# A change to a kernel

A Trainium2 kernel in raw Bass for eight cores. Each change is traced through the code before it is run; then its result is given, and at the end why.

## The inputs

From the reference program:

~~~python
kernel_name = 'mk_prb_d1_jaxref_4096_41db02'
def setup_inputs(seed: int = 0):
    np.random.seed(seed)
    _w = jnp.asarray
    def _L0_attn_setup():
        import math
        import jax, jax.numpy as jnp
        import numpy as np
        IN_F, OUT_F, HID = (4096, 4096, 4096)
        WINDOW, STRIPES = (6, 3)
        def make_sparse_mask(n_in=IN_F, n_out=OUT_F, window=WINDOW, stripes=STRIPES):
            m = np.zeros((n_in, n_out), dtype=np.float32)
            stride = int(math.sqrt(n_in))
            for k in range(stripes):
                ps = stride * k
                for i in range(0, n_in, window):
                    m[ps + i:ps + i + window, i:i + window] = 1.0
            mb = m.astype(bool)
            return jnp.asarray((mb | mb.T).astype(np.float32))
        key = jax.random.key(seed)
        k1, k2, k3, k4 = jax.random.split(key, 4)
        scale = 1.0 / math.sqrt(IN_F)
        x = jax.random.normal(k1, (8, 768, IN_F), dtype=jnp.float32)
        w1 = jax.random.normal(k2, (HID, IN_F), dtype=jnp.float32) * scale
        w2 = jax.random.normal(k3, (OUT_F, HID), dtype=jnp.float32) * scale
        b2 = jax.random.normal(k4, (OUT_F,), dtype=jnp.float32) * scale
        return {'x': x, 'w1': w1, 'w2': w2, 'b2': b2, 'sparse_mask': make_sparse_mask()}
    _L0_attn_in = _L0_attn_setup()
    def _L0_ffn_setup():
        import jax, jax.numpy as jnp
        import numpy as np
        HIDDEN = 4096
        SPARSITY_RATIO = 0.1
        BLOCK_SIZE = max(1, int(HIDDEN * SPARSITY_RATIO * 2))
        def _block_diag_mask(h: int, block_size: int) -> jnp.ndarray:
            idx = jnp.arange(h) // block_size
            return idx[:, None] == idx[None, :]
        key = jax.random.key(seed)
        kx, kw = jax.random.split(key)
        x = jax.random.normal(kx, (8, 2048, HIDDEN), dtype=jnp.float32)
        mask = _block_diag_mask(HIDDEN, BLOCK_SIZE)
        eye = jnp.eye(HIDDEN, dtype=jnp.float32)
        W = eye + 0.1 * jax.random.normal(kw, (HIDDEN, HIDDEN), dtype=jnp.float32)
        W = W * mask.astype(jnp.float32) + eye * (~mask).astype(jnp.float32)
        return {'x': x, 'W': W, 'mask': mask}
    _L0_ffn_in = _L0_ffn_setup()
    _d = {
        "L0_attn_x": _L0_attn_in["x"],
        "L0_attn_w1": _L0_attn_in["w1"],
        "L0_attn_w2": _L0_attn_in["w2"],
        "L0_attn_b2": _L0_attn_in["b2"],
        "L0_attn_sparse_mask": _L0_attn_in["sparse_mask"],
        "L0_ffn_W": _L0_ffn_in["W"],
        "L0_ffn_mask": _L0_ffn_in["mask"],
    }
    _x0 = _d["L0_attn_x"]
    _d["L0_attn_x"] = jax.random.normal(jax.random.fold_in(jax.random.key(seed), 1), (2, 4096, 4096), dtype=_x0.dtype)
    del _x0
    return _d
~~~

## The kernel

This version passes the check below.

~~~python
import numpy as np
import concourse.bass as bass
import concourse.mybir as mybir
from concourse.bass_utils import run_bass_kernel_spmd
from contextlib import ExitStack
F32 = mybir.dt.float32
BF16 = mybir.dt.bfloat16
U8 = mybir.dt.uint8
AF = mybir.ActivationFunctionType
ALU = mybir.AluOpType
AX = mybir.AxisListType
NT = 8192
D = 4096
TS = 512
SC = 32
RC = 64
EPS = 1e-5
NB = 8
EARLY = 6
XS = 8
NQ = 8
NGR = RC // 4
UB = 7
NEGM, EX2E, MSQ, VAR, SD, RSTD, NMR, TOT = 0, 4, 8, 12, 16, 20, 24, 28
def build_program():
    nc = bass.Bass("TRN2", target_bir_lowering=False)
    x_in = nc.dram_tensor("x_in", [RC, 128, D], F32, kind="ExternalInput").ap()
    xres_in = nc.dram_tensor("xres_in", [NT, TS], F32, kind="ExternalInput").ap()
    w1_in = nc.dram_tensor("w1_in", [NB, NQ, 128, 2048], F32, kind="ExternalInput").ap()
    w2_in = nc.dram_tensor("w2_in", [NQ, 128, 2048], F32, kind="ExternalInput").ap()
    b2_in = nc.dram_tensor("b2_in", [128, TS], F32, kind="ExternalInput").ap()
    sm_in = nc.dram_tensor("sm_in", [D, TS], F32, kind="ExternalInput").ap()
    W_in = nc.dram_tensor("W_in", [NQ, 128, 2048], F32, kind="ExternalInput").ap()
    fm_in = nc.dram_tensor("fm_in", [NQ, 128, 2048], U8, kind="ExternalInput").ap()
    perm_in = nc.dram_tensor("perm_in", [128, 128], F32, kind="ExternalInput").ap()
    diag_in = nc.dram_tensor("diag_in", [128, 96], F32, kind="ExternalInput").ap()
    out_t = nc.dram_tensor("out_t", [NT, TS], F32, kind="ExternalOutput").ap()
    with ExitStack() as es:
        E = es.enter_context
        Ab = E(nc.sbuf_tensor("Ab", [128, SC * TS], BF16))
        WmT = E(nc.sbuf_tensor("WmT", [128, SC * TS], BF16))
        w2T = E(nc.sbuf_tensor("w2T", [128, SC * TS], BF16))
        w1r = E(nc.sbuf_tensor("w1r", [128, 8 * 2048], BF16))
        xi = E(nc.sbuf_tensor("xi", [128, 2 * D], BF16))
        aux = E(nc.sbuf_tensor("aux", [128, 6 * TS], F32))
        acc = E(nc.sbuf_tensor("acc", [128, TS], F32))
        csA = E(nc.sbuf_tensor("csA", [128, TS], F32))
        csW = E(nc.sbuf_tensor("csW", [128, TS], F32))
        b2B = E(nc.sbuf_tensor("b2B", [128, TS], F32))
        ta = E(nc.sbuf_tensor("ta", [128, 2 * TS], F32))
        Tq = E(nc.sbuf_tensor("Tq", [128, 1024], F32))
        S = E(nc.sbuf_tensor("S", [128, 1024], F32))
        yb = E(nc.sbuf_tensor("yb", [128, 6 * TS], F32))
        tb = E(nc.sbuf_tensor("tb", [128, 2 * TS], F32))
        tv = E(nc.sbuf_tensor("tv", [128, 2 * TS], F32))
        perm = E(nc.sbuf_tensor("perm", [128, 128], BF16))
        diag = E(nc.sbuf_tensor("diag", [128, 96], F32))
        ones = E(nc.sbuf_tensor("ones", [128, 128], F32))
        onesb = E(nc.sbuf_tensor("onesb", [128, 128], BF16))
        R = E(nc.sbuf_tensor("R", [128, 32], F32))
        Rr = E(nc.sbuf_tensor("Rr", [128, 32], F32))
        R3 = E(nc.sbuf_tensor("R3", [128, 96], BF16))
        Pd = E(nc.sbuf_tensor("Pd", [128, 96], F32))
        stt = E(nc.sbuf_tensor("stt", [128, 3 * 36], F32))
        ps = [E(nc.psum_tensor(f"ps{i}", [128, 512], F32)) for i in range(8)]
        allsems = []
        def sem(name):
            s = E(nc.semaphore("sm_" + name))
            allsems.append(s)
            return s
        c_ld = [sem(f"c_ld{i}") for i in range(3)]
        w2_ld = [sem(f"w2_ld{i}") for i in range(8)]
        w1_ld = [sem(f"w1_ld{i}") for i in range(8)]
        sm_ld = [sem(f"sm_ld{i}") for i in range(6)]
        x_half = sem("x_half")
        x_ld = [sem(f"x_ld{i}") for i in range(XS)]
        W_ld = [sem(f"W_ld{i}") for i in range(3)]
        fm_ld = [sem(f"fm_ld{i}") for i in range(3)]
        xr_ld = [sem(f"xr_ld{i}") for i in range(6)]
        stored = [sem(f"stored{i}") for i in range(6)]
        w1_used = sem("w1_used")
        a_mm = sem("a_mm")
        unit_mm = sem("unit_mm")
        sumw_mm = sem("sumw_mm")
        small_mm = sem("small_mm")
        a_ev = sem("a_ev")
        acc_op = sem("acc_op")
        ones_set = sem("ones_set")
        x_sum = sem("x_sum")
        xsq_read = sem("xsq_read")
        chain = sem("chain")
        r3_set = sem("r3_set")
        var_set = sem("var_set")
        st_set = sem("st_set")
        y_ev = sem("y_ev")
        f_ev = sem("f_ev")
        small_ev = sem("small_ev")
        x_sq = sem("x_sq")
        y_raw = sem("y_raw")
        sumw_ev = sem("sumw_ev")
        sd_set = sem("sd_set")
        prep_a = sem("prep_a")
        prep_b = sem("prep_b")
        prep_v = sem("prep_v")
        gelu_done = sem("gelu_done")
        w_mask = sem("w_mask")
        u_a = sem("u_a")
        u_op = sem("u_op")
        pre_v = sem("pre_v")
        pre_g = sem("pre_g")
        nums = [s.num for s in allsems]
        assert max(nums) - min(nums) + 1 == len(nums), "sems not contiguous"
        nc.gpsimd.sem_clear(range(min(nums), max(nums) + 1))
        nc.all_engine_barrier()
        w2T32 = w2T.ap().rearrange("p (c t) -> p c t", t=TS)
        Ab32 = Ab.ap().rearrange("p (c t) -> p c t", t=TS)
        WmT32 = WmT.ap().rearrange("p (c t) -> p c t", t=TS)
        w1s = w1r.ap().rearrange("p (s d c) -> p s d c", s=8, c=512)
        fms = aux.ap().bitcast(BF16)
        xsq = w1r.ap()[:, 8192:16384].bitcast(F32)
        def xt(j):
            s = j % XS
            if s < 2:
                return xi[:, s * D:(s + 1) * D]
            if s < 4:
                return w1r[:, (s - 2) * D:(s - 1) * D]
            return w2T[:, (s - 4) * D:(s - 3) * D]
        def xc(j, c):
            return xt(j).rearrange("p (h k l) -> p h k l", h=8, l=4)[:, c // 4, :, c % 4]
        def x_count(j):
            return 16 * (j // XS + 1)
        def auxs(k):
            return aux[:, (k % 6) * TS:(k % 6 + 1) * TS]
        def ybs(i):
            return yb[:, (i % 6) * TS:(i % 6 + 1) * TS]
        def two(buf, i):
            return buf[:, (i % 2) * TS:(i % 2 + 1) * TS]
        def st(g, at, n=4):
            return stt[:, (g % 3) * 36 + at:(g % 3) * 36 + at + n]
        def sti(i, at):
            return st(i // 4, at + i % 4, 1)
        pieces = [(b, q) for q in range(8) for b in (0, 1)] + [
            (b, q) for b in range(2, NB) for q in range(8)]
        piece_no = {p: n for n, p in enumerate(pieces)}
        used_at = {n: n + 1 for n in range(64)}
        used_at[14], used_at[13] = 14, 15
        def y_unit(i):
            return i if i < EARLY else 2 * i
        def f_unit(i):
            return EARLY + i if i < EARLY else 2 * i + 1
        def unit_bank(u):
            return ps[u % UB]
        def group_at(i, c):
            for g in range(1, NGR):
                if (i, c) == {1: (6, 6), 2: (10, 4), 3: (13, 28), 4: (17, 16), 5: (20, 28)}.get(g, (4 * g, 20)):
                    return g
            return None
        def group_small(g):
            return 1 + g
        def tensor_program(t):
            def bank_free(u):
                v = u - UB
                if v < 0:
                    t.wait_ge(a_ev, 28 + max(0, u - 3))
                elif v < EARLY:
                    t.wait_ge(y_raw, v + 1)
                elif v < 2 * EARLY:
                    t.wait_ge(f_ev, v - EARLY + 1)
                elif v % 2 == 0:
                    t.wait_ge(y_ev, v // 2 - EARLY + 1)
                else:
                    t.wait_ge(f_ev, v // 2 + 1)
            def y_product(i):
                bank_free(y_unit(i))
                if i == EARLY:
                    t.wait_ge(sumw_ev, 1)
                if i == 0:
                    t.wait_ge(x_half, 16)
                else:
                    t.wait_ge(x_ld[i % XS], x_count(i))
                for c in range(SC):
                    if i == 0 and c == SC // 2:
                        t.wait_ge(x_ld[0], 16)
                    if i == 0 and c >= 28:
                        t.wait_ge(a_ev, c + 1)
                    m = t.matmul(unit_bank(y_unit(i))[:, :], xc(i, c),
                                 Ab32[:, c, :], start=(c == 0), stop=(c == SC - 1))
                m.then_inc(unit_mm, 1)
            def f_product(i):
                bank_free(f_unit(i))
                for c in range(SC):
                    m = t.matmul(unit_bank(f_unit(i))[:, :], xc(i, c),
                                 WmT32[:, c, :], start=(c == 0), stop=(c == SC - 1))
                    if group_at(i, c) is not None:
                        group_product(group_at(i, c))
                m.then_inc(unit_mm, 1)
            def both_products(i):
                bank_free(y_unit(i))
                bank_free(f_unit(i))
                t.wait_ge(x_ld[i % XS], x_count(i))
                for c in range(SC):
                    m = t.matmul(unit_bank(y_unit(i))[:, :], xc(i, c),
                                 Ab32[:, c, :], start=(c == 0), stop=(c == SC - 1))
                    if c == SC - 1:
                        m.then_inc(unit_mm, 1)
                    m = t.matmul(unit_bank(f_unit(i))[:, :], xc(i, c),
                                 WmT32[:, c, :], start=(c == 0), stop=(c == SC - 1))
                    if c == SC - 1:
                        m.then_inc(unit_mm, 1)
                    if group_at(i, c) is not None:
                        group_product(group_at(i, c))
            def w_sum(c):
                if c == 0:
                    bank_free(2 * EARLY)
                m = t.matmul(unit_bank(2 * EARLY)[:, :], onesb[:, :], WmT32[:, c, :],
                             start=(c == 0), stop=(c == SC - 1))
                if c == SC - 1:
                    m.then_inc(sumw_mm, 1)
            def group_product(g):
                t.wait_ge(small_ev, group_small(g))
                t.wait_ge(r3_set, g + 1)
                if g == 0:
                    t.wait_ge(c_ld[2], 16)
                t.matmul(ps[7][:, 0:96], perm[:, :], R3[:, :],
                         start=True, stop=True).then_inc(small_mm, 1)
            for q in range(6):
                for dd in range(4):
                    d = 4 * q + dd
                    for b in (0, 1):
                        n = piece_no[b, q]
                        t.wait_ge(w1_ld[n % 8], 16 * (n // 8 + 1))
                        t.wait_ge(w2_ld[q], 16)
                        for j in range(4):
                            i = t.matmul(ps[b * 4 + j][:, :],
                                         w1s[:, n % 8, dd, j * 128:(j + 1) * 128],
                                         w2T32[:, d, :], start=(d == 0), stop=False)
                        if dd == 3:
                            i.then_inc(w1_used, 1)
            for b in range(NB):
                for q in range(6 if b < 2 else 0, 8):
                    n = piece_no[b, q]
                    t.wait_ge(w1_ld[n % 8], 16 * (n // 8 + 1))
                    t.wait_ge(w2_ld[q], 16)
                    for dd in range(4):
                        d = 4 * q + dd
                        for j in range(4):
                            if d == 0:
                                t.wait_ge(a_ev, 4 * (b - 2) + j + 1)
                            i = t.matmul(ps[(b % 2) * 4 + j][:, :],
                                         w1s[:, n % 8, dd, j * 128:(j + 1) * 128],
                                         w2T32[:, d, :], start=(d == 0), stop=(d == SC - 1))
                            if d == SC - 1:
                                i.then_inc(a_mm, 1)
                            elif dd == 3 and j == 3:
                                i.then_inc(w1_used, 1)
            y_product(0)
            y_product(1)
            t.wait_ge(acc_op, SC)
            t.wait_ge(ones_set, 2)
            t.matmul(ps[7][:, :], ones[:, :], acc[:, :],
                     start=True, stop=True).then_inc(small_mm, 1)
            for i in range(2, EARLY):
                y_product(i)
            for c in range(SC):
                t.wait_ge(w_mask, c + 1)
                w_sum(c)
                for i in range(EARLY):
                    if c == 0:
                        bank_free(f_unit(i))
                    m = t.matmul(unit_bank(f_unit(i))[:, :], xc(i, c),
                                 WmT32[:, c, :], start=(c == 0), stop=(c == SC - 1))
                    if c == SC - 1:
                        m.then_inc(unit_mm, 1)
                if c == 8:
                    group_product(0)
            for i in range(EARLY, RC):
                if 12 <= i < RC - 1:
                    both_products(i)
                else:
                    y_product(i)
                    f_product(i)
        def vector_program(v):
            ops = [0]
            def a_evacuate(k):
                v.wait_ge(a_mm, k + 1)
                v.wait_ge(sm_ld[k % 6], 16 * (k // 6 + 1))
                v.tensor_tensor(Ab32[:, k, :], ps[(k // 4 % 2) * 4 + k % 4][:, :], auxs(k),
                                ALU.mult).then_inc(a_ev, 1)
            def a_accumulate(k):
                v.wait_ge(a_ev, k + 1)
                if k == 0:
                    v.tensor_copy(acc[:, :], Ab32[:, 0, :]).then_inc(acc_op, 1)
                else:
                    v.wait_ge(acc_op, k)
                    v.tensor_tensor(acc[:, :], acc[:, :], Ab32[:, k, :],
                                    ALU.add).then_inc(acc_op, 1)
            def sums(src, dst, read):
                v.tensor_reduce(dst, src.rearrange("p (h k l) -> p k h l", h=8, l=4),
                                AX.XY, ALU.add).then_inc(read, 1)
            def squares_sum(j):
                v.wait_ge(x_sq, j + 1)
                sums(xsq, S[:, 512 + (j % 4) * 128:512 + (j % 4 + 1) * 128], xsq_read)
            def x_sums(j):
                v.wait_ge(x_ld[j % XS], x_count(j))
                if j == 0:
                    v.wait_ge(x_half, 16)
                sums(xt(j), S[:, (j % 4) * 128:(j % 4 + 1) * 128], x_sum)
            def statistics(j):
                squares_sum(j)
                x_sums(j)
            def step(i):
                ops[0] += 1
                i.then_inc(chain, 1)
            def after():
                v.wait_ge(chain, ops[0])
            def group_first(g):
                v.wait_ge(xsq_read, 4 * g + 4)
                v.wait_ge(x_sum, 4 * g + 4)
                step(v.transpose(Tq[:, :], S[:, :]))
                after()
                step(v.tensor_reduce(R[:, :], Tq.ap().rearrange("p (b k) -> p b k", k=32),
                                     AX.X, ALU.add))
                after()
                R8 = R.ap().rearrange("p (b j) -> p b j", j=4)
                Rr8 = Rr.ap().rearrange("p (b j) -> p b j", j=4)
                R38 = R3.ap().rearrange("p (b x j) -> p b x j", x=3, j=4)
                if g >= 1:
                    v.wait_ge(small_mm, group_small(g - 1) + 1)
                step(v.tensor_copy(R38[:, :, 0, :], R8))
                after()
                step(v.tensor_tensor(Rr8, R8, R38[:, :, 0, :], ALU.subtract))
                after()
                step(v.tensor_copy(R38[:, :, 1, :], Rr8))
                after()
                v.tensor_tensor(R38[:, :, 2, :], Rr8, R38[:, :, 1, :],
                                ALU.subtract).then_inc(r3_set, 1)
            def group_moments(g):
                if g == 0:
                    v.wait_ge(c_ld[1], 16)
                v.wait_ge(small_mm, group_small(g) + 1)
                v.tensor_tensor(Pd[:, :], ps[7][:, 0:96], diag[:, :],
                                ALU.mult).then_inc(small_ev, 1)
                v.wait_ge(small_ev, group_small(g) + 1)
                if g >= 3:
                    v.wait_ge(prep_v, 4 * (g - 2))
                    v.wait_ge(prep_b, 4 * (g - 2))
                    v.wait_ge(gelu_done, 4 * (g - 2))
                step(v.tensor_reduce(st(g, TOT, 8), Pd.ap().rearrange("p (b k) -> p b k", k=12),
                                     AX.X, ALU.add))
                after()
                step(v.tensor_scalar(st(g, NEGM), st(g, TOT), -1.0 / D, None, ALU.mult))
                step(v.tensor_scalar(st(g, EX2E), st(g, TOT + 4), 1.0 / D, EPS,
                                     ALU.mult, ALU.add))
                after()
                step(v.tensor_tensor(st(g, MSQ), st(g, NEGM), st(g, NEGM), ALU.mult))
                after()
                v.tensor_tensor(st(g, VAR), st(g, EX2E), st(g, MSQ),
                                ALU.subtract).then_inc(var_set, 1)
            def group_scales(g):
                v.wait_ge(sd_set, g + 1)
                step(v.reciprocal(st(g, RSTD), st(g, SD)))
                after()
                v.tensor_tensor(st(g, NMR), st(g, NEGM), st(g, RSTD),
                                ALU.mult).then_inc(st_set, 1)
            def y_evacuate(i):
                v.wait_ge(unit_mm, y_unit(i) + 1)
                v.wait_ge(u_op, i + 1)
                v.tensor_tensor(ybs(i), unit_bank(y_unit(i))[:, :], ybs(i),
                                ALU.add).then_inc(y_ev, 1)
            def f_evacuate(i):
                v.wait_ge(unit_mm, f_unit(i) + 1)
                v.wait_ge(st_set, i // 4 + 1)
                if i < EARLY:
                    v.wait_ge(xr_ld[i % 6], 16)
                else:
                    v.wait_ge(pre_g, i + 1)
                v.scalar_tensor_tensor(auxs(i), unit_bank(f_unit(i))[:, :], sti(i, RSTD),
                                       auxs(i), ALU.mult, ALU.add).then_inc(f_ev, 1)
            v.memset(ones[:, :], 1.0).then_inc(ones_set, 1)
            v.memset(onesb[:, :], 1.0).then_inc(ones_set, 1)
            for b in range(NB):
                for j in range(4):
                    a_evacuate(4 * b + j)
                for j in range(4):
                    a_accumulate(4 * b + j)
            for j in range(4):
                statistics(j)
            group_first(0)
            statistics(4)
            statistics(5)
            group_moments(0)
            group_scales(0)
            statistics(6)
            statistics(7)
            group_first(1)
            for i in range(4):
                f_evacuate(i)
            group_moments(1)
            group_scales(1)
            f_evacuate(4)
            f_evacuate(5)
            statistics(8)
            statistics(9)
            y_evacuate(6)
            statistics(10)
            f_evacuate(6)
            y_evacuate(7)
            statistics(11)
            f_evacuate(7)
            group_first(2)
            for i in range(8, RC):
                j = i + 4
                if i % 4 == 0:
                    if i > 8:
                        y_evacuate(i - 1)
                    if j < RC:
                        squares_sum(j)
                    if i > 8:
                        f_evacuate(i - 1)
                    group_moments(i // 4)
                    if j < RC:
                        x_sums(j)
                    group_scales(i // 4)
                elif i % 4 == 1:
                    if j < RC:
                        squares_sum(j)
                    y_evacuate(i - 1)
                    if j < RC:
                        x_sums(j)
                    f_evacuate(i - 1)
                else:
                    y_evacuate(i - 1)
                    if j < RC:
                        squares_sum(j)
                    f_evacuate(i - 1)
                    if j < RC:
                        x_sums(j)
                        if j % 4 == 3:
                            group_first(j // 4)
            y_evacuate(RC - 1)
            f_evacuate(RC - 1)
        def scalar_program(s):
            def square(j):
                s.wait_ge(x_ld[j % XS], x_count(j))
                if j == 0:
                    s.wait_ge(x_half, 16)
                    s.wait_ge(a_mm, 32)
                else:
                    s.wait_ge(xsq_read, j)
                s.activation(xsq, xt(j), AF.Square).then_inc(x_sq, 1)
            def raw(i):
                s.wait_ge(unit_mm, i + 1)
                s.activation(ybs(i), unit_bank(i)[:, :], AF.Identity).then_inc(y_raw, 1)
            def root(g):
                s.wait_ge(var_set, g + 1)
                s.activation(st(g, SD), st(g, VAR), AF.Sqrt).then_inc(sd_set, 1)
            def prepare(i):
                prepare_y(i)
                prepare_w(i)
            def prepare_y(i):
                s.wait_ge(st_set, i // 4 + 1)
                if i == 0:
                    s.wait_ge(c_ld[0], 16)
                if i < EARLY:
                    if i >= 2:
                        s.wait_ge(u_a, i - 1)
                    s.activation(two(ta, i), csA[:, :], AF.Identity,
                                 scale=sti(i, NEGM)).then_inc(prep_a, 1)
                else:
                    s.wait_ge(pre_g, i - 5)
                    s.activation(ybs(i), csA[:, :], AF.Identity, scale=sti(i, NEGM))
                if i >= 2:
                    s.wait_ge(u_op, i - 1)
                s.activation(two(tb, i), b2B[:, :], AF.Identity,
                             scale=sti(i, SD)).then_inc(prep_b, 1)
            def prepare_w(i):
                if i == 0:
                    s.wait_ge(sumw_ev, 1)
                if i >= 2:
                    s.wait_ge(pre_v, i - 1)
                s.activation(two(tv, i), csW[:, :], AF.Identity,
                             scale=sti(i, NMR)).then_inc(prep_v, 1)
            def gelu(i):
                if i < EARLY:
                    s.wait_ge(u_op, i + 1)
                else:
                    s.wait_ge(y_ev, i - EARLY + 1)
                s.activation(ybs(i), ybs(i), AF.Gelu, scale=sti(i, RSTD)).then_inc(gelu_done, 1)
            def column_sums_a():
                s.wait_ge(small_mm, 1)
                s.activation(csA[:, :], ps[7][:, :], AF.Identity).then_inc(small_ev, 1)
            def column_sums_w():
                s.wait_ge(sumw_mm, 1)
                s.activation(csW[:, :], unit_bank(2 * EARLY)[:, :],
                             AF.Identity).then_inc(sumw_ev, 1)
            square(0)
            raw(0)
            square(1)
            raw(1)
            column_sums_a()
            square(2)
            raw(2)
            square(3)
            raw(3)
            square(4)
            raw(4)
            raw(5)
            square(5)
            root(0)
            prepare_y(0)
            prepare_y(1)
            square(6)
            square(7)
            column_sums_w()
            root(1)
            gelu(0)
            prepare_w(0)
            prepare_y(2)
            gelu(1)
            prepare_w(1)
            square(8)
            prepare_y(3)
            gelu(2)
            prepare_w(2)
            prepare_y(4)
            gelu(3)
            prepare_w(3)
            square(9)
            prepare_y(5)
            prepare_y(6)
            gelu(4)
            prepare_w(4)
            gelu(5)
            prepare_w(5)
            square(10)
            prepare_y(7)
            prepare_w(6)
            gelu(6)
            square(11)
            prepare_w(7)
            gelu(7)
            square(12)
            for i in range(8, RC):
                if i % 4 == 0:
                    if i > 8:
                        gelu(i - 1)
                    if i + 5 < RC:
                        square(i + 5)
                    root(i // 4)
                    prepare(i)
                    prepare(i + 1)
                else:
                    gelu(i - 1)
                    if i % 4 < 3:
                        prepare(i + 1)
                    if i + 5 < RC:
                        square(i + 5)
            gelu(RC - 1)
        def gpsimd_program(g_):
            def w1_load(n):
                b, q = pieces[n]
                if n >= 8:
                    released(n - 8)
                g_.dma_start(out=w1r[:, (n % 8) * 2048:(n % 8 + 1) * 2048],
                             in_=w1_in[b, q, :, :]
                             ).then_inc(w1_ld[n % 8], 16)
            def released(n):
                b, q = pieces[n]
                if q == 7:
                    g_.wait_ge(a_mm, 4 * (b + 1))
                else:
                    whole = [m for m in range(64) if pieces[m][1] != 7]
                    order = sorted(whole, key=lambda m: used_at[m])
                    g_.wait_ge(w1_used, order.index(n) + 1)
            def x_load(j):
                if j >= XS:
                    g_.wait_ge(unit_mm, f_unit(j - XS) + 1)
                    g_.wait_ge(x_sum, j - XS + 1)
                    g_.wait_ge(x_sq, j - XS + 1)
                elif j >= 4:
                    g_.wait_ge(a_mm, 32)
                elif j >= 2:
                    released(52 + 2 * j)
                    released(53 + 2 * j)
                if j == 0:
                    g_.dma_start(out=xt(0)[:, 0:2048], in_=x_in[0, :, 0:2048]).then_inc(x_half, 16)
                    g_.dma_start(out=xt(0)[:, 2048:D], in_=x_in[0, :, 2048:D]).then_inc(x_ld[0], 16)
                else:
                    g_.dma_start(out=xt(j), in_=x_in[j, :, :]).then_inc(x_ld[j % XS], 16)
            def w_load(q):
                if q < 3:
                    g_.wait_ge(a_ev, 32)
                else:
                    g_.wait_ge(w_mask, 4 * (q - 2))
                g_.dma_start(out=fms[:, (q % 3) * 2048:(q % 3 + 1) * 2048],
                             in_=fm_in[q, :, :]
                             ).then_inc(fm_ld[q % 3], 16)
                g_.dma_start(out=WmT[:, q * 2048:(q + 1) * 2048],
                             in_=W_in[q, :, :]
                             ).then_inc(W_ld[q % 3], 16)
            def mask(q):
                g_.wait_ge(W_ld[q % 3], 16 * (q // 3 + 1))
                g_.wait_ge(fm_ld[q % 3], 16 * (q // 3 + 1))
                for k in range(4):
                    w = WmT32[:, 4 * q + k, :]
                    at = (q % 3) * 2048 + k * 512
                    g_.tensor_tensor(w, w, fms[:, at:at + 512], ALU.mult).then_inc(w_mask, 1)
            def bias(i):
                if i < EARLY:
                    g_.wait_ge(y_raw, i + 1)
                    g_.wait_ge(prep_a, i + 1)
                    g_.tensor_tensor(ybs(i), ybs(i), two(ta, i), ALU.add).then_inc(u_a, 1)
                    g_.wait_ge(u_a, i + 1)
                g_.wait_ge(prep_b, i + 1)
                g_.tensor_tensor(ybs(i), ybs(i), two(tb, i), ALU.add).then_inc(u_op, 1)
            def add_w(i):
                if i < EARLY:
                    g_.wait_ge(f_ev, i + 1)
                else:
                    g_.wait_ge(xr_ld[i % 6], 16 * (i // 6 + 1))
                g_.wait_ge(prep_v, i + 1)
                g_.tensor_tensor(auxs(i), auxs(i), two(tv, i), ALU.add).then_inc(pre_v, 1)
            def add_gelu(i):
                g_.wait_ge(gelu_done, i + 1)
                g_.wait_ge(pre_v, i + 1)
                g_.tensor_tensor(auxs(i), auxs(i), ybs(i), ALU.add).then_inc(pre_g, 1)
            for q in range(8):
                g_.dma_start(out=w2T[:, q * 2048:(q + 1) * 2048],
                             in_=w2_in[q, :, :]).then_inc(w2_ld[q], 16)
                w1_load(2 * q)
                w1_load(2 * q + 1)
            for n in range(16, 64):
                w1_load(n)
            x_load(0)
            g_.dma_start(out=perm[:, :], in_=perm_in[:, :]).then_inc(c_ld[2], 16)
            for j in range(1, 6):
                x_load(j)
            w_load(0)
            w_load(1)
            w_load(2)
            for q in range(NQ):
                mask(q)
                if q + 3 < NQ:
                    w_load(q + 3)
                if q == 0:
                    x_load(6)
                elif q == 2:
                    x_load(7)
            for j in range(8, 8 + EARLY):
                x_load(j)
            bias(0)
            bias(1)
            for i in range(4):
                add_w(i)
                add_gelu(i)
                bias(i + 2)
            bias(6)
            for i in (4, 5):
                add_w(i)
                add_gelu(i)
            bias(7)
            for i in (6, 7):
                add_w(i)
                add_gelu(i)
                x_load(i + 8)
            for i in range(8, RC):
                if i > 8:
                    if i - 1 + XS < RC:
                        x_load(i - 1 + XS)
                    add_gelu(i - 1)
                if i % 4 == 0:
                    bias(i)
                    add_w(i)
                    bias(i + 1)
                    add_w(i + 1)
                elif i % 4 < 3:
                    bias(i + 1)
                    add_w(i + 1)
            add_gelu(RC - 1)
        def sync_program(sy):
            def mask_load(k):
                if k >= 6:
                    sy.wait_ge(a_ev, k - 5)
                sy.dma_start(out=auxs(k), in_=sm_in[k * 128:(k + 1) * 128, :]
                             ).then_inc(sm_ld[k % 6], 16)
            def residual_load(i):
                if i < 6:
                    sy.wait_ge(w_mask, (28, 28, 32, 32, 24, 24)[i])
                else:
                    sy.wait_ge(stored[i % 6], 16 * (i // 6))
                sy.dma_start(out=auxs(i), in_=xres_in[i * 128:(i + 1) * 128, :]
                             ).then_inc(xr_ld[i % 6], 16)
            def store(i):
                if i < EARLY:
                    sy.wait_ge(pre_g, i + 1)
                else:
                    sy.wait_ge(f_ev, i + 1)
                sy.dma_start(out=out_t[i * 128:(i + 1) * 128, :], in_=auxs(i)
                             ).then_inc(stored[i % 6], 16)
            sy.wait_ge(w1_used, 6)
            for k in range(SC):
                mask_load(k)
            sy.dma_start(out=b2B[:, :], in_=b2_in[:, :]).then_inc(c_ld[0], 16)
            sy.dma_start(out=diag[:, :], in_=diag_in[:, :]).then_inc(c_ld[1], 16)
            for i in range(6):
                residual_load(i)
            for i in range(RC):
                store(i)
                if i + 6 < RC:
                    residual_load(i + 6)
            for i in range(6):
                sy.wait_ge(stored[i], 16 * ((RC - 1 - i) // 6 + 1))
        with nc.Block() as block:
            block.tensor(tensor_program)
            block.vector(vector_program)
            block.scalar(scalar_program)
            block.gpsimd(gpsimd_program)
            block.sync(sync_program)
    return nc
def kernel(L0_attn_x, L0_attn_w1, L0_attn_w2, L0_attn_b2, L0_attn_sparse_mask,
           L0_ffn_W, L0_ffn_mask):
    x = np.ascontiguousarray(np.asarray(L0_attn_x, dtype=np.float32)).reshape(NT, D)
    w1 = np.asarray(L0_attn_w1, dtype=np.float32)
    w2 = np.asarray(L0_attn_w2, dtype=np.float32)
    b2 = np.asarray(L0_attn_b2, dtype=np.float32)
    sm = np.asarray(L0_attn_sparse_mask, dtype=np.float32)
    Wf = np.asarray(L0_ffn_W, dtype=np.float32)
    fm = np.asarray(L0_ffn_mask).astype(np.uint8)
    xT = np.ascontiguousarray(x.reshape(RC, 128, 8, 4, 128).transpose(0, 4, 2, 1, 3)
                              ).reshape(RC, 128, D)
    w1T = np.ascontiguousarray(w1.reshape(NQ, 4, 128, NB, 512).transpose(3, 0, 2, 1, 4)
                               ).reshape(NB, NQ, 128, 2048)
    def chunked(rows):
        return np.ascontiguousarray(rows.reshape(TS, NQ, 4, 128).transpose(1, 3, 2, 0)
                                    ).reshape(NQ, 128, 2048)
    p = np.arange(128)
    perm = (p[:, None] % 32 == p[None, :] % 32).astype(np.float32)
    diag = (p[:, None] // 32 == np.arange(96)[None, :] % 4).astype(np.float32)
    nc = build_program()
    in_maps = []
    for c in range(8):
        cs = c * TS
        in_maps.append({
            "x_in": xT,
            "xres_in": np.ascontiguousarray(x[:, cs:cs + TS]),
            "w1_in": w1T,
            "w2_in": chunked(w2[cs:cs + TS, :]),
            "b2_in": np.ascontiguousarray(np.broadcast_to(b2[cs:cs + TS], (128, TS))),
            "sm_in": np.ascontiguousarray(sm[:, cs:cs + TS]),
            "W_in": chunked(Wf[cs:cs + TS, :]),
            "fm_in": chunked(fm[cs:cs + TS, :]),
            "perm_in": perm,
            "diag_in": diag,
        })
    res = run_bass_kernel_spmd(nc, in_maps, core_ids=list(range(8)))
    out = np.concatenate([np.asarray(r["out_t"], dtype=np.float32)
                          for r in res.results], axis=1)
    return out.reshape(2, 4096, 4096)
~~~

## The check

Each version is built for the chip and then run in the instruction-level simulator with its race detector on. The run must end, and the outputs must be finite and agree with the reference within bounds. A version can fail by a data race, a semaphore race, a deadlock, NaN or inf, wrong values, a read of memory that it has not written, or a refusal by the build. The simulator fills memory that was never written with NaN and refuses most reads of bytes that still belong to an earlier tile.

## Change 1, to the kernel above

~~~diff
--- before.py
+++ after.py
@@ -81,7 +81,6 @@
         w1_used = sem("w1_used")
         a_mm = sem("a_mm")
         unit_mm = sem("unit_mm")
-        sumw_mm = sem("sumw_mm")
         small_mm = sem("small_mm")
         a_ev = sem("a_ev")
         acc_op = sem("acc_op")
@@ -97,7 +96,6 @@
         small_ev = sem("small_ev")
         x_sq = sem("x_sq")
         y_raw = sem("y_raw")
-        sumw_ev = sem("sumw_ev")
         sd_set = sem("sd_set")
         prep_a = sem("prep_a")
         prep_b = sem("prep_b")
@@ -156,7 +154,7 @@
                     return g
             return None
         def group_small(g):
-            return 1 + g
+            return 1 if g == 0 else 3 + g
         def tensor_program(t):
             def bank_free(u):
                 v = u - UB
@@ -172,8 +170,6 @@
                     t.wait_ge(f_ev, v // 2 + 1)
             def y_product(i):
                 bank_free(y_unit(i))
-                if i == EARLY:
-                    t.wait_ge(sumw_ev, 1)
                 if i == 0:
                     t.wait_ge(x_half, 16)
                 else:
@@ -209,13 +205,18 @@
                         m.then_inc(unit_mm, 1)
                     if group_at(i, c) is not None:
                         group_product(group_at(i, c))
-            def w_sum(c):
-                if c == 0:
-                    bank_free(2 * EARLY)
-                m = t.matmul(unit_bank(2 * EARLY)[:, :], onesb[:, :], WmT32[:, c, :],
-                             start=(c == 0), stop=(c == SC - 1))
-                if c == SC - 1:
-                    m.then_inc(sumw_mm, 1)
+            def w_sums():
+                t.wait_ge(small_ev, 2)
+                for c in range(SC):
+                    at = 32 * (c % 4)
+                    m = t.matmul(ps[7][at:at + 32, :], onesb[:, at:at + 32],
+                                 WmT32[:, c, :], start=(c < 4), stop=(c >= SC - 4),
+                                 tile_position=(0, at))
+                m.then_inc(small_mm, 1)
+            def w_total():
+                t.wait_ge(small_ev, 3)
+                t.matmul(ps[7][:, :], ones[:, :], csW[:, :],
+                         start=True, stop=True).then_inc(small_mm, 1)
             def group_product(g):
                 t.wait_ge(small_ev, group_small(g))
                 t.wait_ge(r3_set, g + 1)
@@ -263,7 +264,6 @@
                 y_product(i)
             for c in range(SC):
                 t.wait_ge(w_mask, c + 1)
-                w_sum(c)
                 for i in range(EARLY):
                     if c == 0:
                         bank_free(f_unit(i))
@@ -273,11 +273,14 @@
                         m.then_inc(unit_mm, 1)
                 if c == 8:
                     group_product(0)
+            w_sums()
             for i in range(EARLY, RC):
                 if 12 <= i < RC - 1:
                     both_products(i)
                 else:
                     y_product(i)
+                    if i == EARLY:
+                        w_total()
                     f_product(i)
         def vector_program(v):
             ops = [0]
@@ -383,7 +386,9 @@
                     a_evacuate(4 * b + j)
                 for j in range(4):
                     a_accumulate(4 * b + j)
-            for j in range(4):
+            x_sums(0)
+            squares_sum(0)
+            for j in range(1, 4):
                 statistics(j)
             group_first(0)
             statistics(4)
@@ -475,7 +480,7 @@
                              scale=sti(i, SD)).then_inc(prep_b, 1)
             def prepare_w(i):
                 if i == 0:
-                    s.wait_ge(sumw_ev, 1)
+                    s.wait_ge(small_ev, 4)
                 if i >= 2:
                     s.wait_ge(pre_v, i - 1)
                 s.activation(two(tv, i), csW[:, :], AF.Identity,
@@ -490,9 +495,14 @@
                 s.wait_ge(small_mm, 1)
                 s.activation(csA[:, :], ps[7][:, :], AF.Identity).then_inc(small_ev, 1)
             def column_sums_w():
-                s.wait_ge(sumw_mm, 1)
-                s.activation(csW[:, :], unit_bank(2 * EARLY)[:, :],
-                             AF.Identity).then_inc(sumw_ev, 1)
+                s.wait_ge(small_mm, 3)
+                s.activation(csW[:, :], ps[7][:, :], AF.Identity).then_inc(small_ev, 1)
+            def column_sums_w_total():
+                s.wait_ge(small_mm, 4)
+                s.activation(csW[:, :], ps[7][:, :], AF.Identity,
+                             scale=1.0 / 32).then_inc(small_ev, 1)
+            s.wait_ge(ones_set, 1)
+            s.activation(stt[:, 107:108], ones[:, 0:1], AF.Square)
             square(0)
             raw(0)
             square(1)
@@ -506,21 +516,22 @@
             raw(4)
             raw(5)
             square(5)
+            square(6)
             root(0)
             prepare_y(0)
             prepare_y(1)
-            square(6)
+            gelu(0)
+            prepare_y(2)
             square(7)
+            gelu(1)
+            prepare_y(3)
             column_sums_w()
+            gelu(2)
+            column_sums_w_total()
             root(1)
-            gelu(0)
             prepare_w(0)
-            prepare_y(2)
-            gelu(1)
             prepare_w(1)
             square(8)
-            prepare_y(3)
-            gelu(2)
             prepare_w(2)
             prepare_y(4)
             gelu(3)
@@ -700,8 +711,9 @@
             sy.wait_ge(w1_used, 6)
             for k in range(SC):
                 mask_load(k)
+            sy.wait_ge(x_ld[2], 16)
+            sy.dma_start(out=diag[:, :], in_=diag_in[:, :]).then_inc(c_ld[1], 16)
             sy.dma_start(out=b2B[:, :], in_=b2_in[:, :]).then_inc(c_ld[0], 16)
-            sy.dma_start(out=diag[:, :], in_=diag_in[:, :]).then_inc(c_ld[1], 16)
             for i in range(6):
                 residual_load(i)
             for i in range(RC):
~~~

### Trace

1. The diff, hunk by hunk.
- Semaphores `sumw_mm` and `sumw_ev` are removed.
- `group_small(g)` becomes 1 for g = 0 and 3 + g otherwise.
- `y_product` loses its `sumw_ev` wait at i = 6.
- `w_sum(c)` (bank 5) becomes `w_sums()` and `w_total()` in `ps[7]`, counted on `small_mm`. They are called after the early f loop and between `y_product(6)` and `f_product(6)`.
- Vector: for j = 0, `x_sums` comes before `squares_sum`.
- Scalar: `prepare_w(0)` waits `small_ev` 4, `column_sums_w` reads `ps[7]`, `column_sums_w_total` is new, a one-column Square into `stt[:, 107:108]` is added at the front, and the early list is reordered.
- Sync: a wait on `x_ld[2]` is added, and the `diag` load now precedes the `b2B` load.
- The gpsimd program has no hunk.

2. Small counts. PE order on `small_mm` is: acc sums 1, group 0 2, `w_sums` 3, `w_total` 4, group 1 5. `group_moments(1)` waits `group_small(1) + 1` = 5, which agrees. `small_ev` goes: `column_sums_a` 1, moments 0 2, `column_sums_w` 3, total 4, moments 1 5. PE waits 1, 2, 3, 4 before the corresponding products, so each scalar or vector increment is forced after the previous one. For g = 2 the PE waits 5 and the vector waits 6. `group_first(1)` waits `small_mm` 2, and group 0 is number 2. No wait can be met by a wrong increment.

3. Bank 7 and the arithmetic. `w_sums` writes 32 partitions at 0, 32, 64, 96 for c % 4, with `start=(c < 4)`. Is one quadrant's start harmful to another? The Trainium skill's PSUM page gives the cleared region as the bank on the written quadrants only, so quadrants are independent. c = 0..3 start, c = 28..31 stop, and each quadrant gets 8 chunks. `w_total` multiplies by all-ones over 128 partitions, so every chunk sum is counted 32 times, and `scale=1.0 / 32` corrects that. The operands are [128, 32] bf16 by [128, 512] bf16, then fp32 by fp32. `tile_position=(0, at)` agrees with the output's start partition. `onesb` was covered by the PE's earlier `t.wait_ge(ones_set, 2)`, and WmT by `w_mask` 32. Nothing wrong here.

4. Bank 5 without the old sum. Unit 12 (`y_product(6)`) calls `bank_free(12)`, where v = 5, so it waits `y_raw` 6, which is the read of unit 5. The removed `sumw_ev` wait guarded a tenant that is gone. `csW` is read by `w_total` after `small_ev` 3 and rewritten after `small_mm` 4. That is ordered.

5. The warm-up. `stt[:, 107:108]` is column 35 of slot 2, the last of `st(2, TOT, 8)`. Can it collide with the vector's reduce for group 2? That reduce waits on `small_mm` 6, through `r3_set`, through `xsq_read`, through `x_sq`, which the scalar engine raised on later activations. The skill calls ScalarE a strict FIFO, and many activations lie between. `ones` is written before `ones_set` 1, and the two memsets are on one in-order engine. It closes.

6. Vector swap. `x_sums(0)` waits `x_ld[0]` and `x_half` and writes `S[:, 0:128]`; `squares_sum(0)` writes `S[:, 512:640]`. Disjoint, counts unchanged.

7. Sync. `sy.wait_ge(x_ld[2], 16)` follows all mask loads, and `x_load(2)` needs only w1 slots released by PE. No cycle. Might x_load(10) on the same semaphore spoil it? It is issued after `x_sum` 3, which itself needed `x_ld[2]` at 16, so the value 16 belongs to load 2 alone. It closes.

8. The scalar reorder, against the waits. New order after `square(5)`: square 6, root 0, prepare_y 0, prepare_y 1, gelu 0, prepare_y 2, square 7, gelu 1, prepare_y 3, column_sums_w, gelu 2, column_sums_w_total, root 1, prepare_w 0, prepare_w 1.
`square(6)` needs `xsq_read` 6, which is `statistics(5)`, ahead of `group_moments(0)`: fine. `root(0)` needs `var_set` 1, and the PE's group 0 product at c = 8 feeds it.
`gelu(0)` needs `u_op` 1, from `bias(0)`. The gpsimd program first runs `x_load(8)` to `x_load(13)`; the last needs `unit_mm` 12, `x_sum` 6 and `x_sq` 6, all reachable. `bias(0)` and `bias(1)` need `prep_b` 1 and 2, given by `prepare_y(0)` and `prepare_y(1)`. So `u_op` reaches 2.
`prepare_y(2)` needs `u_a` 1 and `u_op` 1; `gelu(1)` needs `u_op` 2; `prepare_y(3)` needs `u_a` 2 and `u_op` 2. All pass. `column_sums_w` needs `small_mm` 3, which PE gives after `small_ev` 2.

9. Now `gelu(2)`: `if i < EARLY: s.wait_ge(u_op, i + 1)`, that is `u_op` 3. Who makes the third increment? Only `bias(2)`. Where is it? In gpsimd, after `bias(0)`, `bias(1)`:
`for i in range(4): add_w(i); add_gelu(i); bias(i + 2)`.
So `bias(2)` is behind `add_w(0)` and `add_gelu(0)`. `add_w(0)` does `g_.wait_ge(prep_v, i + 1)`, that is `prep_v` 1. The only increments of `prep_v` are in `prepare_w`, and the first is `prepare_w(0)`, which the new scalar list puts after `gelu(2)`.
Hence: scalar stands at `gelu(2)` for `u_op` 3; gpsimd stands at `add_w(0)` for `prep_v` 1. Each waits on an instruction behind the other's stalled one. In the old list `gelu(0)` was followed by `prepare_w(0)`, and `prepare_w(1)` also preceded `gelu(2)`, so the cycle did not exist.
Can another engine break it? No other line increments `u_op` or `prep_v`, so no.

10. What else stops. The vector reaches `group_moments(1)`, which needs group 1's product; PE gets through `w_total` (`small_ev` 3), but group 1's `small_ev` 4 comes from `column_sums_w_total`, behind `gelu(2)`. PE and vector stall as well, and sync waits on `pre_g` 1.

11. Weighing. The cycle between `gelu(2)` and `add_w(0)` is certain on every schedule. The remaining doubts are the acceptance of the column-tiled matmul and a strict reading of the `x_ld[2]` wait, and both closed. The run should stop with scalar and gpsimd waiting on each other for ever.

Verdict before the run: it deadlocks (chance of passing: 3 in 100).

### Result

The version deadlocked.

~~~text
DeadlockException: Deadlock detected!
simulate(): machine quiescent with 5 timeline(s) still parked — deadlock:
  Core 0: ACT waits for PL, PL waits for ACT.
  Core 0: ACT is stuck at I-7171 (EventSemaphore, just before kernel.py:493): sm_u_op (Sem177) is 2 and must be >= 3. PL I-8189 (TensorTensor, kernel.py:626) would add 1, but comes 10 instructions after I-8179, where PL is stuck; 61 more instructions would add to it.
  Core 0: PL is stuck at I-8179 (EventSemaphore, just before kernel.py:633): sm_prep_v (Sem173) is 0 and must be >= 1. ACT I-7178 (Activation, kernel.py:486) would add 1, but comes 7 instructions after I-7171, where ACT is stuck; 63 more instructions would add to it.
  Core 0: SP is stuck at I-8978 (EventSemaphore, just before kernel.py:709): sm_pre_g (Sem179) is 0 and must be >= 1. PL I-8183 (TensorTensor, kernel.py:637) would add 1, but comes 4 instructions after I-8179, where PL is stuck; 63 more instructions would add to it.
  Core 0: PE is stuck at I-1829 (EventSemaphore, just before kernel.py:225): sm_small_ev (Sem167) is 3 and must be >= 4. ACT I-7174 (Activation, kernel.py:502) would add 1, but comes 3 instructions after I-7171, where ACT is stuck; 15 more instructions would add to it.
  Core 0: DVE is stuck at I-6005 (EventSemaphore, just before kernel.py:344): sm_small_mm (Sem155) is 4 and must be >= 5. PE I-1831 (Matmult, kernel.py:225) would add 1, but comes 2 instructions after I-1829, where PE is stuck; 14 more instructions would add to it.
~~~

## Trying a fix

Step 9 found this fault: ACT at `gelu(2)` has `sm_u_op` 2 of 3, and PL at `add_w(0)` has `sm_prep_v` 0 of 1. `prepare_w(0)` must precede `gelu(2)`; `column_sums_w_total()` must come before both. This order still leaves `gelu(2)` ahead of `root(1)`.

~~~diff
--- before.py
+++ after.py
@@ -527,8 +527,8 @@
             prepare_y(3)
             column_sums_w()
+            column_sums_w_total()
+            prepare_w(0)
             gelu(2)
-            column_sums_w_total()
             root(1)
-            prepare_w(0)
             prepare_w(1)
             square(8)
~~~

`small_ev` 4 and `prep_v` 1 now arrive before `gelu(2)` waits. `f_evacuate(0)` precedes `group_moments(1)`, so `add_w(0)`, `add_gelu(0)` and `bias(2)` can run without `root(1)`. `gelu(3)` needs `prep_v` 2 and `gelu_done` 2, both earlier. No count changes. What remains is a race or a wrong sum hidden behind the stall, chiefly in the column-tiled sums; the recounted orders make that unlikely. Chance of passing: 90 in 100.

The patched version passed the check.

The pass confirms that the cycle is gone and that the new sums give values within bounds; the patched version was not run on a chip. The patch cures the fault. It gives up `gelu(2)` ahead of the total, but keeps it ahead of `root(1)`. The cause's "must precede" holds only for the printed gpsimd order: `bias(2)` moved ahead of `add_w(0)` is another place to mend, not tested here.

## Why change 1 failed

The deciding rule comes from the code: each engine has one instruction stream, and each of the two waits stood ahead of the increment that the other one needed. Before the change, `prepare_w(0)` stood ahead of `gelu(2)`, which protected these lines. A chip would hang too (not run): the Trainium skill's hang page names unsatisfiable semaphore waits as a cause.

The trace in hindsight. Step 9 decided it. Step 10 also names correctly where PE, DVE and SP stop, and the counts in steps 2 and 8 hold.

The failing run settles that the build accepted the column-tiled matmul, and that `w_sums` and `w_total` ran, since `small_mm` reached 4. Their numerical result is borne out by the patched version, which keeps them and passes.

To carry over. When instructions on one engine are reordered in a hand-synchronised kernel, check, for each wait that now stands ahead of something it used to follow, which instruction raises it and whether that instruction's own engine first waits, directly or through other engines, on something now placed behind that wait.
